# A change to a kernel

A Trainium2 kernel in raw Bass. Each change is traced through the code before it is run; then its result is given, and at the end why.

## The inputs

From the reference program:

~~~python
kernel_name = 'mk_macaron_d1_jaxref_r8_f1ea65'
~~~

The reference program's inputs, by name, type and shape:

~~~text
L0_attn_x: float32 [16, 512, 128]
L0_attn_w_q: float32 [128, 1024]
L0_attn_w_k: float32 [128, 1024]
L0_attn_w_v: float32 [128, 1024]
L0_attn_w_proj: float32 [1024, 128]
L0_attn_b_proj: float32 [128]
L0_attn_ln_gamma: float32 [128]
L0_attn_ln_beta: float32 [128]
L0_ffn_w_gate: float32 [352, 128]
L0_ffn_w_up: float32 [352, 128]
L0_ffn_w_down: float32 [128, 352]
~~~

## The kernel

This version passes the check below. Parts that the changes do not touch are left out, as marked.

~~~python
from contextlib import ExitStack
import concourse.bass as bass
from concourse import mybir
F32 = mybir.dt.float32
F32R = mybir.dt.float32r
ALU = mybir.AluOpType
ACT = mybir.ActivationFunctionType
AX = mybir.AxisListType
B, S, D = 16, 512, 128
NH, HD = 16, 64
PAIRS = NH // 2
NP = B * PAIRS
FF = 352
T = S // 128
# ... lines 15 to 26 left out
    def sb(self, name, shape, dt=F32):
        return self.ctx.enter_context(self.nc.sbuf_tensor(name, shape, dt))
    def ps(self, name, shape):
        return self.ctx.enter_context(self.nc.psum_tensor(name, shape, F32))
    def sem(self, name):
        return self.ctx.enter_context(self.nc.semaphore(name))
# ... lines 33 to 36 left out
def there(n, count):
    return not isinstance(n, int) or 0 <= n < count
def wait(eng, sem, count):
    if not isinstance(count, int) or count > 0:
        eng.wait_ge(sem, count)
class FirstLayer:
# ... lines 43 to 47 left out
    turn_h, down, add = (10, 12, 14, 15), 16, 17
    mom, scale, apply, turn_xm, xf, y0, beta = 18, 19, 20, 21, 22, 22, 32
class LastLayer:
    lead = -1
    mom, scale, apply, gamma = 14, 16, 17, 18
# ... lines 53 to 56 left out
    turn_h, down, add = (49, 50, 51, 52), 54, 55
def batch_at(layer, slot, b, t):
    c = b + layer.lead - slot // 32
    return [c] if slot % 32 == t and 0 <= c < B else []
# ... lines 61 to 64 left out
def half(n):
    return slice(64 * n, 64 * n + 64)
def tiles(ap):
    return ap.rearrange("p (t d) -> p t d", t=T)
def each_tile(ap):
    return ap[:, :].rearrange("p (o d) -> p o d", o=1).broadcast_to([128, T, D])
class Norm:
# ... lines 72 to 85 left out
    def moments(self, nc, dve, c, src):
        v = nc.vector
        for t in range(T):
            ins = v.bn_stats(self.stats[:, t, :], src[:, t * D:(t + 1) * D])
        ins.then_inc(self.s_stats, 1)
        dve.wait_ge(self.s_stats, c + 1)
        v.scalar_tensor_tensor(self.mean[:, :], self.stats[:, :, 1], -1.0, self.stats[:, :, 4], ALU.mult, ALU.subtract)
        for t in range(T):
            ins = v.bn_aggr(self.mv[:, t, :], self.stats[:, t, :])
        ins.then_inc(self.s_mom, 1)
        dve.wait_ge(self.s_mom, c + 1)
        v.tensor_scalar(self.mean[:, :], self.mean[:, :], 0.5, None, ALU.mult)
        v.tensor_scalar(self.var[:, :], self.mv[:, :, 1], self.eps, None, ALU.add).then_inc(self.s_var, 1)
    def scales(self, nc, pool, neg_half, c):
        g = nc.gpsimd
        pool.wait_ge(self.s_var, c + 1)
        g.tensor_tensor(self.rstd[:, :], self.var[:, :], neg_half[:, 0:T], ALU.pow).then_inc(self.s_rstd, 1)
        pool.wait_ge(self.s_rstd, c + 1)
        g.tensor_tensor(self.off[:, :], self.mean[:, :], self.rstd[:, :], ALU.mult).then_inc(self.s_off, 1)
    def apply(self, nc, act, c, dst, src):
        act.wait_ge(self.s_off, c + 1)
        for t in range(T):
            ins = nc.scalar.activation(dst[:, t * D:(t + 1) * D], src[:, t * D:(t + 1) * D], ACT.Identity,
                                       scale=self.rstd[:, t:t + 1], bias=self.off[:, t:t + 1])
        ins.then_inc(self.s_out, 1)
class Quant:
    def __init__(self, mem, name, n):
        self.amax, self.scale, self.tie, self.inv = (
            mem.sb(f"{name}_{k}", [128, n]) for k in ("amax", "scale", "tie", "inv"))
# ... lines 115 to 122 left out
    def maxima(self, nc, dve, c, val, b):
# ... lines 124 to 127 left out
        v.tensor_scalar(self.scale[:, b], self.amax[:, b], -SIXTH, -1e-12, ALU.mult, ALU.min).then_inc(self.s_scales, 1)
        dve.wait_ge(self.s_scales, c + 1)
        v.reciprocal(self.inv[:, b], self.tie[:, b]).then_inc(self.s_inv, 1)
    def divide(self, nc, pool, c, val, b):
        pool.wait_ge(self.s_inv, c + 1)
        nc.gpsimd.tensor_tensor(blocks(val), blocks(val), per_block(self.inv[:, b], b.stop - b.start),
                                ALU.mult).then_inc(self.s_scaled, 1)
    def magics(self, nc, act, c, magic, val):
        act.wait_ge(self.s_scaled, c + 1)
        nc.scalar.activation(magic, val, ACT.Abs, scale=STEPS).then_inc(self.s_magic, 1)
    def round(self, nc, dve, c, magic, val):
        dve.wait_ge(self.s_magic, c + 1)
        nc.vector.scalar_tensor_tensor(val, magic, LEAST, val, ALU.max, ALU.add).then_inc(self.s_added, 1)
        dve.wait_ge(self.s_added, c + 1)
        nc.vector.scalar_tensor_tensor(val, magic, LEAST, val, ALU.max, ALU.subtract).then_inc(self.s_grid, 1)
    def rescale(self, nc, pool, c, val, b):
        pool.wait_ge(self.s_grid, c + 1)
        nc.gpsimd.tensor_tensor(blocks(val), blocks(val), per_block(self.scale[:, b], b.stop - b.start),
                                ALU.mult).then_inc(self.s_quant, 1)
class Ffn:
# ... lines 148 to 154 stand in the diff
        self.hqT = mem.sb(f"{name}hqT", [128, FT, S])
        self.pF = mem.ps(f"{name}pF", [128, S])
        self.qx = Quant(mem, f"{name}qx", T * XB)
        self.qh = Quant(mem, f"{name}qh", T * HB)
        self.s_xqT_ps = mem.sem(f"{name}s_xqT_ps")
        self.s_xqT = mem.sem(f"{name}s_xqT")
# ... lines 161 to 178 left out
    def pe_turn(self, dst, src):
        return self.nc.tensor.transpose(dst, src, self.ident[:, :])
    def pe_x(self, pe, c):
        pe.wait_ge(self.qx.s_quant, c + 1)
        for t in range(T):
            ins = self.pe_turn(self.pF[:, t * D:(t + 1) * D], self.xn[:, t * D:(t + 1) * D])
        ins.then_inc(self.s_xqT_ps, 1)
    def pe_gate(self, pe, c, k):
# ... lines 187 to 190 left out
        for n in range(2):
            ins = self.nc.tensor.matmul(self.bank(c, k)[half(n), 0:FF], self.xqT[:, k * 128 + 64 * n:k * 128 + 64 * n + 64],
                                        self.wguT[:, 0, 0:FF], start=True, stop=True)
        ins.then_inc(self.s_gate, 1)
    def pe_up(self, pe, c, k):
# ... lines 196 to 201 left out
        for n in range(2):
            ins = self.nc.tensor.matmul(self.bank(c, k)[half(n), 0:FF], self.xqT[:, k * 128 + 64 * n:k * 128 + 64 * n + 64],
                                        self.wguT[:, 1, 0:FF], start=True, stop=True)
        ins.then_inc(self.s_up, 1)
    def pe_h(self, pe, c, k):
# ... lines 207 to 212 left out
        row = self.row(k)
        for ch in range(FT):
            f0 = min(ch * 128, FF - 128)
            ins = self.nc.tensor.transpose(self.pF[:, ch * 128:(ch + 1) * 128], row[:, f0:f0 + 128], self.ident[:, :])
        ins.then_inc(self.s_hT_ps, 1)
    def pe_down(self, pe, c):
        pe.wait_ge(self.s_hT, 4 * c + 4)
        for t in range(T):
            for ch in range(FT):
                for n in range(2):
                    ins = self.nc.tensor.matmul(self.pF[half(n), t * D:(t + 1) * D],
                                                self.hqT[:, ch, t * 128 + 64 * n:t * 128 + 64 * n + 64],
                                                self.wdT[:, ch, :], start=ch == 0, stop=ch == FT - 1)
        ins.then_inc(self.s_down, 1)
    def act_x(self, act, c):
        act.wait_ge(self.s_xqT_ps, c + 1)
        self.nc.scalar.activation(self.xqT[:, :], self.pF[:, :], ACT.Copy).then_inc(self.s_xqT, 1)
    def act_tanh(self, act, c, k):
        act.wait_ge(self.s_gate, 4 * c + k + 1)
        self.nc.scalar.activation(self.row(k), self.bank(c, k)[:, 0:FF], ACT.Tanh, scale=0.5).then_inc(self.s_tanh, 1)
    def act_h(self, act, c, k):
        act.wait_ge(self.s_hT_ps, 4 * c + k + 1)
        self.nc.scalar.activation(self.hqT[:, :, k * 128:(k + 1) * 128],
                                  self.pF[:, 0:FP].rearrange("p (c k) -> p c k", c=FT), ACT.Copy).then_inc(self.s_hT, 1)
# ... lines 237 to 240 left out
    def dve_silu(self, dve, c, k):
        dve.wait_ge(self.s_tanh, 4 * c + k + 1)
        self.nc.vector.scalar_tensor_tensor(self.row(k), self.row(k), 1.0, self.bank(c, k)[:, 0:FF],
                                            ALU.add, ALU.mult).then_inc(self.s_silu, 1)
    def dve_h(self, dve, c, k):
        dve.wait_ge(self.s_up, 4 * c + k + 1)
        self.nc.vector.scalar_tensor_tensor(self.row(k), self.row(k), 0.5, self.bank(c, k)[:, 0:FF],
                                            ALU.mult, ALU.mult).then_inc(self.s_h, 1)
# ... lines 249 to 265 left out
def make_program(nc, x_in, w_q, w_k, w_v, w_proj, b_proj, gamma_in, beta_in, w_gate, w_up, w_down, out):
    v, a, g, pe_ = nc.vector, nc.scalar, nc.gpsimd, nc.tensor
    x_g = x_in.rearrange("b (t p) d -> b p t d", p=128)
    out_g = out.rearrange("b (t p) d -> b p t d", p=128)
    KT = S // 128
    GP = 4
    ROUNDS = KT * (NP // GP)
    SCALE = float(HD) ** -0.5
    NW = FT * FP
    def steps(eng, body):
# ... lines 276 to 290 stand in the diff
        neg_half = m.sb("neg_half", [128, T])
        gamma = m.sb("gamma", [128, D])
        beta = m.sb("beta", [128, D])
# ... lines 294 to 300 stand in the diff
        sel = m.sb("sel", [128, 2, 128], F32R)
        xin = m.sb("xin", [128, T * D])
# ... lines 303 to 318 stand in the diff
        REC = m.sb("REC", [128, 4, 4])
        RC = m.sb("RC", [128, 2, 4, 4], F32R)
        RROW = m.sb("RROW", [128, S], F32R)
        nmax = [m.sb(f"nmax{i}", [128, 2, KT], F32R) for i in range(2)]
        pS = m.ps("pS", [128, 2, S])
        pX = m.ps("pX", [128, 2, S])
        pO = m.ps("pO", [128, S])
        pM = m.ps("pM", [128, S])
        F = Ffn(nc, m, "F", ident, wguT, wdT, 0)
        L = Ffn(nc, m, "L", ident, wguT, wdT, 1)
        F.spare, F.alone = (F.pF, pO, pM, pS[:, 0, :]), 0
        L.spare, L.alone = (L.pF, pO, pM, pS[:, 0, :]), B - 1
        norm_x = Norm(m, "nx", 1e-5)
        norm_x1 = Norm(m, "nx1", 1e-5)
        norm_y = Norm(m, "ny", 1e-6)
        norm_x2 = Norm(m, "nx2", 1e-5)
        s_ident = m.sem("s_ident")
        s_const = m.sem("s_const")
# ... lines 337 to 342 stand in the diff
        s_one = m.sem("s_one")
        s_zero = m.sem("s_zero")
        s_ones = m.sem("s_ones")
        s_x = m.sem("s_x")
        s_x1 = m.sem("s_x1")
# ... lines 348 to 360 stand in the diff
        s_va = m.sem("s_va")
        s_qlo = m.sem("s_qlo")
        s_klo = m.sem("s_klo")
        s_xs = m.sem("s_xs")
        s_max = m.sem("s_max")
        s_sh = m.sem("s_sh")
# ... lines 367 to 370 left out
        s_ot = m.sem("s_ot")
        s_l = m.sem("s_l")
        s_lrow = m.sem("s_lrow")
        s_lc = m.sem("s_lc")
        s_rec = m.sem("s_rec")
        s_rhi = m.sem("s_rhi")
        s_rlo = m.sem("s_rlo")
        s_rrow = m.sem("s_rrow")
        s_rb = m.sem("s_rb")
# ... lines 380 to 385 stand in the diff
                wraw = L.h[:, 0:NW].rearrange("p (k f) -> p k f", k=3)
                sp.dma_start(tiles(xin[:, :]), x_g[0]).then_inc(s_x, 16)
                sp.wait_ge(s_pad, 1)
                for k, w in enumerate((w_gate, w_up)):
                    sp.dma_start(wraw[:, k, 0:256].rearrange("p (t d) -> p t d", t=2),
                                 w[0:256, :].rearrange("(t p) d -> p t d", p=128)).then_inc(s_wraw, 16)
# ... lines 392 to 399 stand in the diff
                sp.wait_ge(s_ones, 5)
                def body(b, p, bpar):
                    i = PAIRS * b + p
                    new = 1 - p % 2
                    if p % 2 == 1 and there(i - 2, NP):
                        sp.wait_ge(s_rlo, i // 2)
                        for j in range(4):
                            for hl in range(2):
                                r = 4 * hl + j
                                sp.dma_start(RROW[r:r + 1, :].bitcast(F32), RC[:, hl, j, :].bitcast(F32)).then_inc(s_rrow, 16)
                    if there(i + 1, NP):
                        sp.wait_ge(s_max, 4 * (i + 2))
                        for hd in range(2):
                            sp.dma_start(SH[new][64 * hd:64 * hd + 1, :].bitcast(F32),
                                         nmax[new][:, hd, :].bitcast(F32)).then_inc(s_sh, 16)
                    if p == 4 and there(b + 2, B) and there(b + 1, B):
                        sp.wait_ge(s_x1, b + 2)
                        sp.dma_start(tiles(xin[:, :]), x_g[b + 2]).then_inc(s_x, 16)
                    if p == 6 and there(b - 2, B):
                        sp.wait_ge(s_res, b - 1)
                        sp.dma_start(out_g[b - 2], tiles(X2[b % 2][:, :])).then_inc(s_out, 16)
                    if p % 2 == 0 and there(i - 1, NP):
                        sp.wait_ge(s_lrow, i // 2)
                        for j in range(4):
                            sp.dma_start(LC[:, j, :], LROW[32 * j:32 * j + 1, :]).then_inc(s_lc, 16)
                steps(sp, body)
                sp.wait_ge(s_out, 16 * B)
            @block.gpsimd
            def _(pool):
                g.memset(L.h[:, 0:NW], 0.0).then_inc(s_pad, 1)
# ... lines 430 to 434 left out
                g.memset(ones[:, :], 1.0).then_inc(s_one, 1)
                pool.wait_ge(s_one, 1)
# ... lines 437 to 442 left out
                def first_ffn(b, t):
                    for c, k in parts_at(FirstLayer, FirstLayer.divide_h, b, t):
                        F.pool_divide_h(pool, c, k)
                    for c, k in parts_at(FirstLayer, FirstLayer.rescale_h, b, t):
                        F.pool_rescale_h(pool, c, k)
                    for c in batch_at(FirstLayer, FirstLayer.scale, b, t):
                        norm_x1.scales(nc, pool, neg_half, c)
# ... lines 450 to 456 stand in the diff
                                        ALU.add).then_inc(s_x1b, 1)
                    for c in batch_at(FirstLayer, FirstLayer.scale_x, b, t):
                        if c > 0:
                            norm_x.scales(nc, pool, neg_half, c)
                    for c in batch_at(FirstLayer, FirstLayer.divide_x, b, t):
                        if c > 0:
                            F.pool_divide_x(pool, c)
                    for c in batch_at(FirstLayer, FirstLayer.rescale_x, b, t):
                        if c > 0:
                            F.pool_rescale_x(pool, c)
                def last_ffn(b, t):
                    for c, k in parts_at(LastLayer, LastLayer.divide_h, b, t):
                        L.pool_divide_h(pool, c, k)
                    for c, k in parts_at(LastLayer, LastLayer.rescale_h, b, t):
                        L.pool_rescale_h(pool, c, k)
                    for c in batch_at(LastLayer, LastLayer.scale, b, t):
                        norm_y.scales(nc, pool, neg_half, c)
# ... lines 474 to 483 stand in the diff
                        L.pool_divide_x(pool, c)
                    for c in batch_at(LastLayer, LastLayer.rescale_x, b, t):
                        L.pool_rescale_x(pool, c)
                def body(b, p, bpar):
                    i = PAIRS * b + p
                    par = p % 2
                    for s in range(KT):
                        if s == 0 and p % 2 == 1 and there(i - 2, NP):
                            pool.wait_ge(s_rec, i // 2)
                            wait(pool, s_rrow, 128 * (i // 2 - 1))
                            g.tensor_tensor(RC[:, 0, :, :], REC[:, :, :],
                                            ones[:, 0:16].rearrange("p (h t) -> p h t", h=4), ALU.mult).then_inc(s_rhi, 1)
                            pool.wait_ge(s_rhi, i // 2)
                            g.tensor_tensor(RC[:, 1, :, :], REC[:, :, :], RC[:, 0, :, :].bitcast(F32),
                                            ALU.subtract).then_inc(s_rlo, 1)
                        first_ffn(b, 4 * p + s)
                        last_ffn(b, 4 * p + s)
                        if s == 1 and there(i, NP):
                            pool.wait_ge(s_exp, 4 * i + 2)
                            wait(pool, s_l, (i - 3) // 2 + 1)
                            for hd in range(2):
                                ins = g.tensor_tensor(ES[i % 3][:, hd, :], E[0][:, hd, :], E[1][:, hd, :], ALU.add)
                            ins.then_inc(s_add, 1)
                        if s > 1 and there(i, NP):
                            pool.wait_ge(s_exp, 4 * i + s + 1)
                            pool.wait_ge(s_add, 3 * i + s - 1)
                            for hd in range(2):
                                ins = g.tensor_tensor(ES[i % 3][:, hd, :], ES[i % 3][:, hd, :], E[s][:, hd, :], ALU.add)
                            ins.then_inc(s_add, 1)
                steps(pool, body)
            @block.scalar
            def _(act):
# ... lines 516 to 518 left out
                for k in range(3):
                    act.wait_ge(s_wT_ps, k + 1)
                    src = (pO, pM, pX[:, 0, :])[k]
                    dst = wguT[:, k, :] if k < 2 else wdT[:, :, :].rearrange("p t d -> p (t d)")
                    a.activation(dst, src[:, 0:FP], ACT.Copy, scale=1.0 if k < 2 else 0.5).then_inc(s_wT, 1)
                def first_ffn_psum(b, t):
                    for c in batch_at(FirstLayer, FirstLayer.turn_x + 1, b, t):
                        F.act_x(act, c)
                    for c, k in parts_behind(FirstLayer, FirstLayer.gate, b, t):
                        F.act_tanh(act, c, k)
                    for c, k in parts_behind(FirstLayer, FirstLayer.turn_h, b, t):
# ... lines 530 to 536 stand in the diff
                    for c, k in parts_behind(LastLayer, LastLayer.gate, b, t):
                        L.act_tanh(act, c, k)
                    for c, k in parts_behind(LastLayer, LastLayer.turn_h, b, t):
                        L.act_h(act, c, k)
# ... lines 541 to 549 stand in the diff
                    for c in batch_at(FirstLayer, FirstLayer.magic_x, b, t):
                        if c > 0:
                            F.act_magic_x(act, c)
                def last_ffn(b, t):
# ... lines 554 to 560 stand in the diff
                        L.act_magic_x(act, c)
                def body(b, p, bpar):
                    i = PAIRS * b + p
                    for s in range(KT):
                        t = 4 * p + s
                        first_ffn_psum(b, t)
                        last_ffn_psum(b, t)
                        if there(i, NP):
                            act.wait_ge(s_scores, 4 * i + s + 1)
                            wait(act, s_pv, 4 * i - 3 + s)
                            wait(act, s_add, 3 * i - 2 + max(s - 1, 0))
# ... lines 572 to 591 stand in the diff
                        last_ffn(b, t)
                steps(act, body)
            @block.vector
            def _(dve):
                for i in range(2):
                    v.memset(SH[i][:, :].bitcast(F32), 0.0)
                v.memset(RROW[:, :].bitcast(F32), 0.0)
                v.memset(onesr[:, :].bitcast(F32), 1.0).then_inc(s_ones, 1)
# ... lines 600 to 602 left out
                for j in range(2):
                    for hd in range(2):
                        r = 2 * j + hd
                        v.tensor_tensor(sel[0:8, j, half(hd)], ident[0:8, r:r + 1].broadcast_to([8, 64]),
                                        ident[0:8, 4 + r:5 + r].broadcast_to([8, 64]), ALU.add).then_inc(s_ones, 1)
# ... lines 608 to 615 left out
                def maxima(x, px, t):
                    if there(x, NP):
                        dve.wait_ge(s_xs, 4 * x + t + 1)
                        if t == 0:
                            wait(dve, s_sh, 32 * (x - 1))
                        v.tensor_reduce(nmax[px % 2][:, :, t:t + 1], pX[:, :, :], AX.X, ALU.max,
                                        negate=True).then_inc(s_max, 1)
                def first_ffn_psum(b, t):
# ... lines 624 to 627 left out
                    for c in batch_at(FirstLayer, FirstLayer.add, b, t):
                        dve.wait_ge(F.s_down, c + 1)
                        v.tensor_tensor(X1[c % 3][:, :], F.pF[:, :], xin[:, :], ALU.add).then_inc(s_x1, 1)
                def last_ffn_psum(b, t):
                    for c, k in parts_behind(LastLayer, LastLayer.gate, b, t):
                        L.dve_silu(dve, c, k)
                    for c, k in parts_behind(LastLayer, LastLayer.up, b, t):
                        L.dve_h(dve, c, k)
                    for c in batch_at(LastLayer, LastLayer.add, b, t):
# ... lines 637 to 642 stand in the diff
                        F.dve_round_h(dve, c, k)
                    for c in batch_at(FirstLayer, FirstLayer.mom, b, t):
                        dve.wait_ge(s_x1, c + 1)
                        norm_x1.moments(nc, dve, c, X1[c % 3])
                    for c in batch_at(FirstLayer, FirstLayer.mom_x, b, t):
                        if c > 0:
# ... lines 649 to 657 left out
                def last_ffn(b, t):
                    for c, k in parts_at(LastLayer, LastLayer.max_h, b, t):
                        L.dve_max_h(dve, c, k)
                    for c, k in parts_at(LastLayer, LastLayer.round_h, b, t):
                        L.dve_round_h(dve, c, k)
                    for c in batch_at(LastLayer, LastLayer.mom, b, t):
                        dve.wait_ge(s_yacc, PAIRS // 2 * (c + 1))
                        norm_y.moments(nc, dve, c, Yacc[c % 2])
# ... lines 666 to 676 stand in the diff
                    for c in batch_at(LastLayer, LastLayer.max_x, b, t):
                        dve.wait_ge(norm_x2.s_out, c + 1)
                        L.dve_max_x(dve, c)
                    for c in batch_at(LastLayer, LastLayer.round_x, b, t):
                        L.dve_round_x(dve, c)
                def body(b, p, bpar):
                    i = PAIRS * b + p
                    par = p % 2
                    for s in range(KT):
                        t = 4 * p + s
                        if s == 0 and p % 2 == 1 and there(i - 2, NP):
                            dve.wait_ge(s_lc, 64 * (i // 2))
                            v.reciprocal(REC[:, :, :], LC[:, :, :]).then_inc(s_rec, 1)
# ... lines 690 to 709 stand in the diff
                            dve.wait_ge(s_proj, (i - 3) // 2)
                            dve.wait_ge(s_y0, bo + 1)
                            wait(dve, s_yacc, (i - 5) // 2)
                            v.tensor_tensor(Yacc[yp][:, :], pX[:, 0, :], Yacc[yp][:, :], ALU.add).then_inc(s_yacc, 1)
                        first_ffn(b, t)
# ... lines 715 to 717 left out
            def _(pe):
                pe.wait_ge(s_ident, 3)
                pe.wait_ge(L.qh.s_quant, 1)
                for k in range(3):
                    dst = (pO, pM, pX[:, 0, :])[k]
# ... lines 723 to 733 stand in the diff
                        pe.wait_ge(s_qlo, i + 1)
# ... lines 735 to 741 stand in the diff
                            ins = pe_.matmul(pS[:, hd, :], lhs, qq[half(hd), :], start=n == 0, stop=n == 3)
                    ins.then_inc(s_scores, 1)
                def for_maxima(x, px, t):
                    if there(x, NP):
                        if t == 0:
# ... lines 747 to 753 stand in the diff
                        ins.then_inc(s_xs, 1)
                def times_v(i, p, kt):
                    if there(i, NP):
                        of, j = (p // GP) % 2, p % GP
                        if j == 0:
# ... lines 759 to 764 stand in the diff
                            ins = pe_.matmul(pO[half(hd), :], VA[of][:, kt, j * 128 + 64 * hd:j * 128 + 64 * hd + 64],
                                             E[kt][:, hd, :], start=kt == 0, stop=kt == KT - 1)
                        ins.then_inc(s_pv, 1)
# ... lines 768 to 774 stand in the diff
                            ins = pe_.matmul(pM[r:r + 32, :], ones[:, 0:32], ES[(i - 2 + j) % 3][:, hd, :], start=True, stop=True)
                    ins.then_inc(s_l, 1)
                def project(i, p):
                    po = (p - 5) % PAIRS
                    pe.wait_ge(s_norm, i - 3)
                    pe.wait_ge(s_max, 4 * min(i + 2, NP))
                    wait(pe, s_yacc, (i - 5) // 2)
                    for t in range(T):
                        for j in range(2):
                            for n in range(2):
                                ins = pe_.matmul(pX[half(n), 0, t * 128:(t + 1) * 128],
                                                 ON[j][:, t * 128 + 64 * n:t * 128 + 64 * n + 64], wp[:, po + j, :],
                                                 start=j == 0, stop=j == 1)
# ... lines 788 to 794 stand in the diff
                            pe.wait_ge(s_wT, 3)
                        F.pe_gate(pe, c, k)
                    for c, k in parts_at(FirstLayer, FirstLayer.up, b, t):
                        F.pe_up(pe, c, k)
                    for c, k in parts_at(FirstLayer, FirstLayer.turn_h, b, t):
                        F.pe_h(pe, c, k)
                    for c in batch_at(FirstLayer, FirstLayer.down, b, t):
                        F.pe_down(pe, c)
                    for c in batch_at(FirstLayer, FirstLayer.turn_xm, b, t):
# ... lines 804 to 810 stand in the diff
                        wait(pe, s_res, c)
                        L.pe_x(pe, c)
                    for c, k in parts_at(LastLayer, LastLayer.gate, b, t):
                        L.pe_gate(pe, c, k)
                    for c, k in parts_at(LastLayer, LastLayer.up, b, t):
                        L.pe_up(pe, c, k)
                    for c, k in parts_at(LastLayer, LastLayer.turn_h, b, t):
                        L.pe_h(pe, c, k)
                    for c in batch_at(LastLayer, LastLayer.down, b, t):
# ... lines 820 to 857 stand in the diff
                            project(i, p)
# ... lines 859 to 876 stand in the diff
        "L0_attn_ln_gamma", "L0_attn_ln_beta", "L0_ffn_w_gate", "L0_ffn_w_up", "L0_ffn_w_down"]
def kernel(**inputs):
    import numpy as _np
    import concourse.bacc as _bacc
    from concourse import mybir as _mybir
# ... lines 882 to 892 left out
~~~

## The check

Each version is built for the chip and then run in the instruction-level simulator with its race detector on. The run must end, and the outputs must be finite and agree with the reference within bounds. A version can fail by a data race, a semaphore race, a deadlock, NaN or inf, wrong values, a read of memory that it has not written, or a refusal by the build. The simulator fills memory that was never written with NaN and refuses most reads of bytes that still belong to an earlier tile.

## Change 1, to the kernel above

~~~diff
--- before.py
+++ after.py
@@ -148,7 +148,6 @@
     def __init__(self, nc, mem, name, ident, wguT, wdT, w0):
         self.nc, self.ident, self.wguT, self.wdT, self.w0 = nc, ident, wguT, wdT, w0
         self.xn = mem.sb(f"{name}xn", [128, T * D])
-        self.xm = mem.sb(f"{name}xm", [128, T * D])
         self.xqT = mem.sb(f"{name}xqT", [128, S])
         self.h = mem.sb(f"{name}h", [128, T * FF])
         self.mag = mem.sb(f"{name}mag", [128, T * FF])
@@ -276,15 +275,14 @@
         for b in range(-2, B + 2):
             for p in range(PAIRS):
                 body(b, p, b % 2)
+    def v_place(r):
+        c, k = r // 8, r % 8
+        p, s = ((-2, 0), (-1, 0), (0, 0), (0, 3), (1, 0), (2, 0), (3, 0), (4, 0))[k]
+        return PAIRS * c + p, 3 if c == 0 and k < 2 else s
     def rounds_at(i, s):
-        if s == 2:
-            return {-1: (0,), 0: (2,)}.get(i, ())
-        if s == 3:
-            return (1,) if i == -1 else (i + 3,) if 0 <= i < ROUNDS - 3 else ()
-        return ()
-    def round_place(i, p, bpar, r):
-        k = r if r < 4 else p + 3
-        return k % 4, (k // 4) % 2, (bpar if k < 8 else 1 - bpar) if k >= 3 else 0
+        return [r for r in range(max(i - 8, 0), min(i + 9, ROUNDS)) if v_place(r) == (i, s)]
+    def rounds_until(i, s):
+        return sum(v_place(r) <= (i, s) for r in range(ROUNDS))
     with ExitStack() as scope:
         m = Mem(nc, scope)
         ident = m.sb("ident", [128, 128])
@@ -294,7 +292,8 @@
         bproj = m.sb("bproj", [128, D])
         wguT = m.sb("wguT", [128, 2, FP])
         wdT = m.sb("wdT", [128, FT, D])
-        w_raw = m.sb("w_raw", [128, 3, NH * HD])
+        wv = m.sb("wv", [128, NH * HD])
+        W = [m.sb(f"W{k}", [128, 2, NH * HD], F32R) for k in ("hi", "lo")]
         wp = m.sb("wp", [128, PAIRS, D])
         ones = m.sb("ones", [128, 128])
         onesr = m.sb("onesr", [128, 128], F32R)
@@ -303,16 +302,17 @@
         X1 = [m.sb(f"X1{i}", [128, T * D]) for i in range(3)]
         Yacc = [m.sb(f"Yacc{i}", [128, T * D]) for i in range(2)]
         X2 = [m.sb(f"X2{i}", [128, T * D]) for i in range(2)]
-        xf = [m.sb(f"xf{i}", [128, S]) for i in range(2)]
-        QH = [m.sb(f"QH{i}", [128, S], F32R) for i in range(4)]
-        QL = [m.sb(f"QL{i}", [128, S], F32R) for i in range(4)]
-        KH = [m.sb(f"KH{i}", [128, S], F32R) for i in range(4)]
-        KL = [m.sb(f"KL{i}", [128, S], F32R) for i in range(4)]
+        xf = m.sb("xf", [128, S])
+        xs = [m.sb(f"xs{k}", [128, S], F32R) for k in ("hi", "lo")]
+        QH = [m.sb(f"QH{i}", [128, S], F32R) for i in range(3)]
+        QL = [m.sb(f"QL{i}", [128, S], F32R) for i in range(3)]
+        KH = [m.sb(f"KH{i}", [128, S], F32R) for i in range(3)]
+        KL = [m.sb(f"KL{i}", [128, S], F32R) for i in range(3)]
         SH = [m.sb(f"SH{i}", [128, S], F32R) for i in range(2)]
         VA = [m.sb(f"VA{i}", [128, KT, S]) for i in range(2)]
         E = [m.sb(f"E{kt}", [128, 2, S]) for kt in range(KT)]
         ES = [m.sb(f"ES{i}", [128, 2, S]) for i in range(3)]
-        OT = [m.sb(f"OT{i}", [128, S]) for i in range(4)]
+        OT = [m.sb(f"OT{i}", [128, S]) for i in range(3)]
         ON = [m.sb(f"ON{i}", [128, S]) for i in range(2)]
         LROW = m.sb("LROW", [128, S])
         LC = m.sb("LC", [128, 4, 4])
@@ -337,6 +337,8 @@
         s_wraw = m.sem("s_wraw")
         s_raw = m.sem("s_raw")
         s_pad = m.sem("s_pad")
+        s_whi = m.sem("s_whi")
+        s_wlo = m.sem("s_wlo")
         s_wT_ps = m.sem("s_wT_ps")
         s_wT = m.sem("s_wT")
         s_wp = m.sem("s_wp")
@@ -348,13 +350,14 @@
         s_x1b = m.sem("s_x1b")
         s_xmT_ps = m.sem("s_xmT_ps")
         s_xf = m.sem("s_xf")
+        s_xlo = m.sem("s_xlo")
         s_y0 = m.sem("s_y0")
         s_gam = m.sem("s_gam")
         s_x2 = m.sem("s_x2")
         s_res = m.sem("s_res")
         s_out = m.sem("s_out")
-        s_q = m.sem("s_q")
-        s_k = m.sem("s_k")
+        s_side = m.sem("s_side")
+        s_qk = m.sem("s_qk")
         s_v = m.sem("s_v")
         s_qhi = m.sem("s_qhi")
         s_khi = m.sem("s_khi")
@@ -380,6 +383,7 @@
         s_norm = m.sem("s_norm")
         s_proj = m.sem("s_proj")
         s_yacc = m.sem("s_yacc")
+        raw = [E[k][:, :, :].rearrange("p h n -> p (h n)") for k in range(2)]
         with nc.Block() as block:
             @block.sync
             def _(sp):
@@ -392,8 +396,8 @@
                     sp.dma_start(wraw[0:FF - 256, k, 256:384], w[256:FF, :]).then_inc(s_wraw, 16)
                 sp.dma_start(wraw[:, 2, 0:256], w_down[:, 0:256]).then_inc(s_wraw, 16)
                 sp.dma_start(wraw[:, 2, 256 + FP - FF:FP], w_down[:, 256:FF]).then_inc(s_wraw, 16)
-                for k, w in enumerate((w_q, w_k, w_v)):
-                    sp.dma_start(w_raw[:, k, :], w).then_inc(s_raw, 16)
+                for dst, w in ((raw[0], w_q), (raw[1], w_k), (wv[:, :], w_v)):
+                    sp.dma_start(dst, w).then_inc(s_raw, 16)
                 sp.dma_start(wp[:, :, :], w_proj.rearrange("(j p) d -> p j d", p=128)).then_inc(s_wp, 16)
                 for dst, src in ((gamma, gamma_in), (beta, beta_in), (bproj, b_proj)):
                     sp.dma_start(dst[:, :], src.rearrange("(a d) -> a d", a=1).broadcast_to([128, D])).then_inc(s_const, 16)
@@ -450,7 +454,7 @@
                     for c in batch_at(FirstLayer, FirstLayer.y0, b, t):
                         pool.wait_ge(norm_x1.s_out, c + 1)
                         wait(pool, norm_y.s_out, c - 1)
-                        g.tensor_tensor(tiles(Yacc[c % 2][:, :]), tiles(F.xm[:, :]), each_tile(bproj),
+                        g.tensor_tensor(tiles(Yacc[c % 2][:, :]), tiles(F.xn[:, :]), each_tile(bproj),
                                         ALU.add).then_inc(s_y0, 1)
                     for c in batch_at(FirstLayer, FirstLayer.beta, b, t):
                         g.tensor_tensor(tiles(X1[c % 3][:, :]), tiles(X1[c % 3][:, :]), each_tile(beta),
@@ -474,10 +478,10 @@
                     for c in batch_at(LastLayer, LastLayer.gamma, b, t):
                         if c < B - 1:
                             pool.wait_ge(norm_y.s_out, c + 1)
-                            g.tensor_tensor(tiles(L.xm[:, :]), tiles(L.xm[:, :]), each_tile(gamma), ALU.mult).then_inc(s_gam, 1)
+                            g.tensor_tensor(tiles(L.xn[:, :]), tiles(L.xn[:, :]), each_tile(gamma), ALU.mult).then_inc(s_gam, 1)
                             pool.wait_ge(s_gam, c + 1)
                             wait(pool, s_out, 16 * (c - 1))
-                            g.tensor_tensor(X2[c % 2][:, :], L.xm[:, :], X1[c % 3][:, :], ALU.add).then_inc(s_x2, 1)
+                            g.tensor_tensor(X2[c % 2][:, :], L.xn[:, :], X1[c % 3][:, :], ALU.add).then_inc(s_x2, 1)
                     for c in batch_at(LastLayer, LastLayer.scale_x, b, t):
                         norm_x2.scales(nc, pool, neg_half, c)
                     for c in batch_at(LastLayer, LastLayer.divide_x, b, t):
@@ -530,7 +534,8 @@
                         F.act_h(act, c, k)
                     for c in batch_at(FirstLayer, FirstLayer.xf, b, t):
                         act.wait_ge(s_xmT_ps, c + 1)
-                        a.activation(xf[c % 2][:, :], F.pF[:, :], ACT.Copy).then_inc(s_xf, 1)
+                        a.activation(xs[0][:, :], F.pF[:, :], ACT.Copy)
+                        a.activation(xf[:, :], F.pF[:, :], ACT.Copy).then_inc(s_xf, 1)
                 def last_ffn_psum(b, t):
                     for c in batch_at(LastLayer, LastLayer.turn_x + 1, b, t):
                         L.act_x(act, c)
@@ -541,9 +546,14 @@
                 def first_ffn(b, t):
                     for c, k in parts_at(FirstLayer, FirstLayer.magic_h, b, t):
                         F.act_magic_h(act, c, k)
+                    for c in batch_at(FirstLayer, FirstLayer.down, b, t):
+                        if c == 0:
+                            act.wait_ge(s_raw, 48)
+                            for k in range(2):
+                                a.activation(W[0][:, k, :], raw[k], ACT.Copy).then_inc(s_whi, 1)
                     for c in batch_at(FirstLayer, FirstLayer.apply, b, t):
                         wait(act, s_y0, c)
-                        norm_x1.apply(nc, act, c, F.xm, X1[c % 3])
+                        norm_x1.apply(nc, act, c, F.xn, X1[c % 3])
                     for c in batch_at(FirstLayer, FirstLayer.apply_x, b, t):
                         if c > 0:
                             norm_x.apply(nc, act, c, F.xn, xin)
@@ -554,7 +564,7 @@
                     for c, k in parts_at(LastLayer, LastLayer.magic_h, b, t):
                         L.act_magic_h(act, c, k)
                     for c in batch_at(LastLayer, LastLayer.apply, b, t):
-                        norm_y.apply(nc, act, c, L.xm, Yacc[c % 2])
+                        norm_y.apply(nc, act, c, L.xn, Yacc[c % 2])
                     for c in batch_at(LastLayer, LastLayer.apply_x, b, t):
                         norm_x2.apply(nc, act, c, L.xn, X2[c % 2])
                     for c in batch_at(LastLayer, LastLayer.magic_x, b, t):
@@ -572,20 +582,18 @@
                             a.activation(E[s][:, :, :], pS[:, :, :], ACT.Exp).then_inc(s_exp, 1)
                         if s == 0 and there(i - 1, NP):
                             act.wait_ge(s_pv, 4 * i)
-                            wait(act, s_norm, i - 4)
-                            a.activation(OT[(p - 1) % 4][:, :], pO[:, :], ACT.Copy).then_inc(s_ot, 1)
-                        if s == 0 and there(i + 2, NP):
-                            act.wait_ge(s_q, i + 3)
-                            a.activation(QH[(p + 2) % 4][:, :], pM[:, :], ACT.Copy, scale=SCALE).then_inc(s_qhi, 1)
+                            wait(act, s_norm, i - 3)
+                            a.activation(OT[(i - 1) % 3][:, :], pO[:, :], ACT.Copy).then_inc(s_ot, 1)
                         if s == 1 and there(i + 2, NP):
-                            act.wait_ge(s_k, i + 3)
-                            a.activation(KH[(p + 2) % 4][:, :], pM[:, :], ACT.Copy).then_inc(s_khi, 1)
+                            act.wait_ge(s_qk, i + 3)
+                            a.activation(QH[(i + 2) % 3][:, :], pM[:, :], ACT.Copy, scale=SCALE).then_inc(s_qhi, 1)
+                            a.activation(KH[(i + 2) % 3][:, :], pO[:, :], ACT.Copy).then_inc(s_khi, 1)
                         if s == 2 and p % 2 == 0 and there(i - 1, NP):
                             act.wait_ge(s_l, i // 2)
                             wait(act, s_lc, 64 * (i // 2 - 1))
                             a.activation(LROW[:, :], pM[:, :], ACT.Copy).then_inc(s_lrow, 1)
                         for r in rounds_at(i, s):
-                            kt, of, _ = round_place(i, p, bpar, r)
+                            kt, of = r % 4, (r // 4) % 2
                             act.wait_ge(s_v, r + 1)
                             a.activation(VA[of][:, kt, :], pM[:, :], ACT.Copy).then_inc(s_va, 1)
                         first_ffn(b, t)
@@ -637,6 +645,14 @@
                         dve.wait_ge(L.s_down, c + 1)
                         v.tensor_tensor(X2[c % 2][:, :], L.pF[:, :], X2[c % 2][:, :], ALU.add).then_inc(s_res, 1)
                 def first_ffn(b, t):
+                    for c in batch_at(FirstLayer, FirstLayer.xf, b, t):
+                        dve.wait_ge(s_xf, c + 1)
+                        v.tensor_tensor(xs[1][:, :], F.pF[:, :], xs[0][:, :].bitcast(F32), ALU.subtract).then_inc(s_xlo, 1)
+                    for c in batch_at(FirstLayer, FirstLayer.down, b, t):
+                        if c == 0:
+                            for k in range(2):
+                                dve.wait_ge(s_whi, k + 1)
+                                v.tensor_tensor(W[1][:, k, :], raw[k], W[0][:, k, :].bitcast(F32), ALU.subtract).then_inc(s_wlo, 1)
                     for c, k in parts_at(FirstLayer, FirstLayer.max_h, b, t):
                         F.dve_max_h(dve, c, k)
                     for c, k in parts_at(FirstLayer, FirstLayer.round_h, b, t):
@@ -666,11 +682,11 @@
                     for c in batch_at(LastLayer, LastLayer.gamma, b, t):
                         if c == B - 1:
                             dve.wait_ge(norm_y.s_out, c + 1)
-                            v.tensor_tensor(tiles(L.xm[:, :]), tiles(L.xm[:, :]), each_tile(gamma), ALU.mult).then_inc(s_gam, 1)
+                            v.tensor_tensor(tiles(L.xn[:, :]), tiles(L.xn[:, :]), each_tile(gamma), ALU.mult).then_inc(s_gam, 1)
                             dve.wait_ge(s_gam, c + 1)
                             dve.wait_ge(s_x1b, c + 1)
                             wait(dve, s_out, 16 * (c - 1))
-                            v.tensor_tensor(X2[c % 2][:, :], L.xm[:, :], X1[c % 3][:, :], ALU.add).then_inc(s_x2, 1)
+                            v.tensor_tensor(X2[c % 2][:, :], L.xn[:, :], X1[c % 3][:, :], ALU.add).then_inc(s_x2, 1)
                     for c in batch_at(LastLayer, LastLayer.mom_x, b, t):
                         dve.wait_ge(s_x2, c + 1)
                         norm_x2.moments(nc, dve, c, X2[c % 2])
@@ -690,20 +706,19 @@
                         if s == 3 and there(i - 3, NP):
                             dve.wait_ge(s_rb, i - 2)
                             wait(dve, s_proj, (i - 3) // 2)
-                            v.tensor_tensor(ON[(p - 3) % 2][:, :], OT[(p - 3) % 4][:, :], pM[:, :], ALU.mult).then_inc(s_norm, 1)
+                            v.tensor_tensor(ON[(p - 3) % 2][:, :], OT[(i - 3) % 3][:, :], pM[:, :], ALU.mult).then_inc(s_norm, 1)
                         first_ffn_psum(b, t)
                         last_ffn_psum(b, t)
                         if s < 2:
                             maxima(i + 1, p + 1, s + 2)
                         else:
                             maxima(i + 2, p, s - 2)
-                        if s == 0 and there(i + 2, NP):
+                        if s == 1 and there(i + 2, NP):
                             dve.wait_ge(s_qhi, i + 3)
-                            v.scalar_tensor_tensor(QL[(p + 2) % 4][:, :], pM[:, :], SCALE, QH[(p + 2) % 4][:, :].bitcast(F32),
+                            v.scalar_tensor_tensor(QL[(i + 2) % 3][:, :], pM[:, :], SCALE, QH[(i + 2) % 3][:, :].bitcast(F32),
                                                    ALU.mult, ALU.subtract).then_inc(s_qlo, 1)
-                        if s == 1 and there(i + 2, NP):
                             dve.wait_ge(s_khi, i + 3)
-                            v.scalar_tensor_tensor(KL[(p + 2) % 4][:, :], pM[:, :], 1.0, KH[(p + 2) % 4][:, :].bitcast(F32),
+                            v.scalar_tensor_tensor(KL[(i + 2) % 3][:, :], pO[:, :], 1.0, KH[(i + 2) % 3][:, :].bitcast(F32),
                                                    ALU.mult, ALU.subtract).then_inc(s_klo, 1)
                         if s == 1 and p % 2 == 1 and there(i - 4, NP):
                             bo, yp = (b, bpar) if p >= 4 else (b - 1, 1 - bpar)
@@ -723,11 +738,16 @@
                     for ch in range(FT):
                         ins = F.pe_turn(dst[:, ch * 128:(ch + 1) * 128], L.h[:, k * FP + ch * 128:k * FP + (ch + 1) * 128])
                     ins.then_inc(s_wT_ps, 1)
-                def per_head(k, p, x):
-                    for hd in range(2):
-                        ins = pe_.matmul(pM[half(hd), :], w_raw[:, k, p * 128 + 64 * hd:p * 128 + 64 * hd + 64], x,
-                                         start=True, stop=True)
-                    return ins
+                def query_key(i, p, turn):
+                    cols = slice(p * 128, p * 128 + 128)
+                    if turn == 1:
+                        pe.wait_ge(s_side, i + 1)
+                    for n, (w, x) in enumerate(((0, 0), (0, 1), (1, 0))):
+                        for side in range(2):
+                            k = (side + turn) % 2
+                            ins = pe_.matmul((pM, pO)[k][:, :], W[w][half(side), k, cols], xs[x][half(side), :],
+                                             start=turn == 0 and n == 0, stop=turn == 1 and n == 2)
+                    ins.then_inc(s_side if turn == 0 else s_qk, 1)
                 def scores(i, p, kt):
                     cols = slice(kt * 128, kt * 128 + 128)
                     if kt == 0:
@@ -735,7 +755,7 @@
                         pe.wait_ge(s_klo, i + 1)
                         pe.wait_ge(s_sh, 32 * (i + 1))
                     wait(pe, s_exp, 4 * i + kt)
-                    f = p % 4
+                    f = i % 3
                     for n, (kk, qq) in enumerate(((KH[f], QH[f]), (KH[f], QL[f]), (KL[f], QH[f]), (onesr, SH[p % 2]))):
                         for hd in range(2):
                             lhs = kk[half(hd), :] if n == 3 else kk[half(hd), cols]
@@ -747,7 +767,7 @@
                             pe.wait_ge(s_khi, x + 1)
                             wait(pe, s_yacc, (x - 5) // 2)
                         wait(pe, s_max, 4 * x + t)
-                        f = px % 4
+                        f = x % 3
                         for hd in range(2):
                             ins = pe_.matmul(pX[:, hd, :], QH[f][half(hd), :].rearrange("p (q t) -> p t q", t=KT)[:, t, :], KH[f][half(hd), :],
                                              start=True, stop=True)
@@ -759,6 +779,7 @@
                             pe.wait_ge(s_va, i + kt + 1)
                         if kt == 0:
                             wait(pe, s_ot, i)
+                            pe.wait_ge(s_klo, min(i + 3, NP))
                         if not there(i + 1, NP):
                             pe.wait_ge(s_exp, 4 * i + kt + 1)
                         for hd in range(2):
@@ -768,7 +789,7 @@
                 def row_sums(i):
                     pe.wait_ge(s_add, 3 * i)
                     wait(pe, s_norm, min(i - 3, NP))
-                    pe.wait_ge(s_klo, min(i + 3, NP))
+                    pe.wait_ge(s_qlo, min(i + 3, NP))
                     for j in range(2):
                         for hd in range(2):
                             r = 32 * (2 * j + hd)
@@ -788,7 +809,7 @@
                     ins.then_inc(s_proj, 1)
                 def first_ffn(b, t):
                     for c in batch_at(FirstLayer, FirstLayer.turn_x, b, t):
-                        wait(pe, s_xf, c)
+                        wait(pe, s_xlo, c)
                         F.pe_x(pe, c)
                     for c, k in parts_at(FirstLayer, FirstLayer.gate, b, t):
                         if c == 0 and k == 0:
@@ -804,7 +825,7 @@
                         pe.wait_ge(norm_x1.s_out, c + 1)
                         pe.wait_ge(s_x1, c + 1)
                         for n in range(T):
-                            ins = F.pe_turn(F.pF[:, n * D:(n + 1) * D], F.xm[:, n * D:(n + 1) * D])
+                            ins = F.pe_turn(F.pF[:, n * D:(n + 1) * D], F.xn[:, n * D:(n + 1) * D])
                         ins.then_inc(s_xmT_ps, 1)
                 def last_ffn(b, t):
                     for c in batch_at(LastLayer, LastLayer.turn_x, b, t):
@@ -820,38 +841,39 @@
                         L.pe_down(pe, c)
                 def body(b, p, bpar):
                     i = PAIRS * b + p
-                    x = xf[bpar if p + 2 < PAIRS else 1 - bpar][:, :]
-                    p2 = (p + 2) % PAIRS
                     for s in range(KT):
                         if there(i, NP):
                             scores(i, p, s)
                         if s == 3 and there(i - 3, NP):
                             pe.wait_ge(s_rrow, 128 * ((i - 1) // 2))
                             pe.wait_ge(s_lrow, min(i, NP) // 2)
-                            pe.wait_ge(s_klo, min(i + 3, NP))
+                            pe.wait_ge(s_qlo, min(i + 3, NP))
                             wait(pe, s_norm, i - 3)
                             pe_.matmul(pM[:, :], sel[0:64, (i - 3) % 2, :], RROW[0:64, :], start=True, stop=True).then_inc(s_rb, 1)
+                        if s == 1 and there(i + 2, NP):
+                            if p == 6:
+                                pe.wait_ge(s_xlo, b + 2)
+                            if i == -2:
+                                pe.wait_ge(s_wlo, 2)
+                                pe.wait_ge(s_wp, 16)
+                                pe.wait_ge(s_ones, 5)
+                                pe.wait_ge(s_one, 1)
+                            wait(pe, s_va, rounds_until(i, 0))
+                            wait(pe, s_ot, i)
+                            query_key(i + 2, (p + 2) % PAIRS, 0)
                         if s < 2:
                             for_maxima(i + 1, p + 1, s + 2)
                         else:
                             for_maxima(i + 2, p + 2, s - 2)
+                        if s == 1 and there(i + 2, NP):
+                            query_key(i + 2, (p + 2) % PAIRS, 1)
                         if s == 0:
                             times_v(i - 1, (p - 1) % PAIRS, KT - 1)
-                        else:
-                            times_v(i, p, s - 1)
-                        if s == 0 and there(i + 2, NP):
-                            if p == 6:
-                                pe.wait_ge(s_xf, b + 2)
-                            if i == -2:
-                                pe.wait_ge(s_raw, 48)
-                                pe.wait_ge(s_wp, 16)
-                                pe.wait_ge(s_ones, 5)
-                                pe.wait_ge(s_one, 1)
-                            wait(pe, s_va, min(i + 3, ROUNDS) if i > 0 else 2 if i == 0 else 0)
-                            per_head(0, p2, x).then_inc(s_q, 1)
-                        if s == 1 and there(i + 2, NP):
-                            pe.wait_ge(s_qlo, i + 3)
-                            per_head(1, p2, x).then_inc(s_k, 1)
+                        if s == 2:
+                            times_v(i, p, 0)
+                            times_v(i, p, 1)
+                        if s == 3:
+                            times_v(i, p, 2)
                         first_ffn(b, 4 * p + s)
                         last_ffn(b, 4 * p + s)
                         if s == 1 and p % 2 == 1 and there(i - 4, NP):
@@ -859,18 +881,17 @@
                         if s == 2 and p % 2 == 0 and there(i - 1, NP):
                             row_sums(i)
                         for r in rounds_at(i, s):
-                            kt, of, xb = round_place(i, p, bpar, r)
-                            pe.wait_ge(s_klo, min(i + 3, NP))
+                            kt, of = r % 4, (r // 4) % 2
                             wait(pe, s_va, r)
-                            if there(i - 3, NP):
-                                pe.wait_ge(s_norm, i - 2)
-                            elif i == 2:
+                            pe.wait_ge(s_qlo, i + 3 if s == 3 else i + 2)
+                            wait(pe, s_norm, i - 2 if s == 3 else i - 3)
+                            if i == 3:
                                 pe.wait_ge(s_lrow, 1)
-                            if p == 5:
+                            if p == 6:
                                 pe.wait_ge(s_xf, b + 2)
                             for n in range(2):
-                                ins = pe_.matmul(pM[half(n), :], xf[xb][:, kt * 128 + 64 * n:kt * 128 + 64 * n + 64],
-                                                 w_raw[:, 2, of * S:of * S + S], start=True, stop=True)
+                                ins = pe_.matmul(pM[half(n), :], xf[:, kt * 128 + 64 * n:kt * 128 + 64 * n + 64],
+                                                 wv[:, of * S:of * S + S], start=True, stop=True)
                             ins.then_inc(s_v, 1)
                 steps(pe, body)
 _INS = ["L0_attn_x", "L0_attn_w_q", "L0_attn_w_k", "L0_attn_w_v", "L0_attn_w_proj", "L0_attn_b_proj",
~~~

### Trace

1. In diff order:
 - `xm` goes; xn takes its uses.
 - `v_place`, `rounds_at` and `rounds_until` replace `round_place`.
 - `w_raw` becomes `wv` plus F32R `W` hi/lo. `xf` becomes single and `xs` hi/lo is added. QH, QL, KH, KL and OT drop from 4 to 3.
 - Semaphores s_whi, s_wlo, s_xlo, s_side and s_qk are added; s_q and s_k go.
 - w_q and w_k are staged in E[0] and E[1].
 - ACT writes xs[0], xf and W[0]; DVE writes xs[1] and W[1].
 - Q now lands in pM and K in pO, both at s=1. The ring index becomes i%3.
 - PE gains `query_key`, `times_v` moves, and the V rounds and pM waits change.

2. Space per partition: xm −4096, weights 20480−12288=+8192, xf −2048, xs +4096, twelve-tile rings −8192, OT −2048. The net is −4096 bytes, so there is no new pressure.

3. Weight staging. E[k] holds 2·512=1024 floats, the width of w_q. SP loads it with s_raw to 48. ACT waits 48, writes W[0] for k=0,1, and DVE waits s_whi k+1 before subtracting. PE waits `s_wlo` 2 at i=-2, so wv is covered through that chain too. Does exp overwrite raw early? Exp at i=0 needs scores, which follow the PE wait. Could DVE stall ahead of ACT at slot 16? The last turn_h slot is 15 and PE's `down` is slot 16, so the quantising of c=0 does not depend on the DVE work behind this wait. Closed.

4. xf/xs timing. Slot 22 is p=5, s=2. The waits `s_xf, b+2` and `s_xlo, b+2` at p=6 fit c=b+1 written there; the lead itself is left out. The last query of batch b runs at p=5, s=1, and ACT waits s_qk i+3 there before slot 22. DVE's xs[1] write follows s_xf. The last V round of a batch is k=7 at p=4, s=0, and ACT has waited s_v for it. The next batch's k=0 is at p=6, with the s_xf wait. The ACT pair on pF increments only on its second instruction; the Trainium skill's PSUM page describes ScalarE as strict FIFO, so DVE reading pF and xs[0] after s_xf is ordered. PE's next F.pF use, turn_x, waits s_xlo c. Closed.

5. xm folded into xn. In F, the earlier reader of xn is pe_x; act_x waits s_xqT_ps before ACT reaches slot 20. turn_xm reads xn and ACT waits s_xmT_ps at slot 22. Pool's y0 reads it at slot 22, then norm_x.scales for the next batch sits below it in pool code, and norm_x.apply waits s_off. The slot numbers of scale_x and apply_x are left out. The xin reload follows s_x1 from slot 17, which is consistent with their lying after 22, but that spacing is not printed. In L: apply writes xn, gamma multiplies, s_x2 is raised, norm_x2 moments wait s_x2, and its apply then writes xn. That chain closes it for both pool and DVE at c=B-1.

6. Matmul maths. Turn 0: side 0 writes pM (k=0), side 1 writes pO (k=1), both started at n=0. Turn 1: side 0 writes pO, side 1 writes pM, start=False, stop at n=2. Each bank gets both 64-row halves of hi·hi, hi·lo and lo·hi. Can different row tiles hit one bank together? The PSUM page says that collides. Within a turn the halves use different banks; between turns PE waits s_side i+1, raised by turn 0's last matmul (pair 0 gives 1). The for_maxima between them writes only pX, so neither group's bits are cleared. The omitted lo·lo term is of second order.

7. pO lifetime. times_v(i-1,3) at s=0, ACT copies OT, PE waits s_ot i, query at s=1, ACT KH, DVE KL, then times_v(i,0) at s=2 waits s_klo i+3. At i=-1 no times_v has run: what orders DVE's KL read of pair 0 before the pO rewrite? for_maxima(0,1) at (-2,3) waits s_max 1, raised by maxima(0,0) at DVE s=2, behind KL. At i=0, for_maxima(1,1) waits s_max 5, raised behind KL of pair 1. Closed.

8. pM lifetime. v_place gives r=0 (-2,3), 1 (-1,3), 2 (0,0), 3 (0,3), 4 (1,0), 7 (4,0), 8 (6,0), 11 (8,3), 127 (124,0). `rounds_at` searches i-8..i+8, which contains i+2 and i+3. `rounds_until(-1,0)`=1, correct. row_sums waits s_qlo i+3; rb waits s_lrow and s_norm i-3; V at s=3 waits s_norm i-2. V at s=0 waits s_norm i-3, and the extra s_lrow wait at i=3 covers row_sums of i=2. At i=5, 13, ... there is no V at s=0, so does the query overwrite rb's result before DVE's norm at (i-1,3)? for_maxima(i+1,2) at s=0 waits s_max 4i+6, raised by maxima(i+1,1), which stands after norm on the FIFO DVE. The suspicion closes.

9. Rings of three. QH[(i+2)%3] replaces pair i-1, whose scores ended at (i-1,3); s_qk i+3 is a later PE completion. QL and KL follow s_qhi and s_khi. OT[(i-1)%3] replaces pair i-4; ACT waits s_norm i-3, exactly its count. DVE's norm index agrees.

10. times_v. At s=2, scores(i,2) has waited s_exp 4i+2, covering E[0] and E[1]. At s=3, 4i+3 covers E[2]. The last pair uses its explicit s_exp wait. Pair 0 needs s_va 1,2 at s=2, 3 at s=3 and 4 at (1,0): rounds at (-2,3), (-1,3), (0,0), (0,3) precede. VA[1] is rewritten from 8c+1, after ACT's s_pv 4i at i=8c. Exp at s=3 needs s_pv 4i, given at PE s=0.

11. Deadlock at s=1: PE finishes scores, turn 0, for_maxima 3, turn 1. ACT's s_qk and DVE's s_xs need only these. The s_max wait of turn 0's neighbour comes from DVE s=0. Project needs maxima(i+1,3), which stands ahead of QL and KL. V at (8c,3) needs norm, which needs the rb issued before it. No cycle appears.

12. The forecast is a pass. The riskiest access is the pM rewrite at i≡5 mod 8, closed by s_max 4i+6; the pO rewrite at i=-1 is closed similarly. What remains open is the unprinted slot spacing around F.xn.

Verdict before the run: it passes the check (chance of passing: 77 in 100).

### Result

The version passed the check. It also gave the right result on a Trainium2 chip.

## Why change 1 passed

A near version failed with a data race:

~~~text
PsumBankConflict: PSUM bank conflict (core 0): PE WRITE(pO) and the earlier PE WRITE(pO) both use PSUM bank 4, partitions 0-31, and nothing orders them: the earlier instruction is PE instruction #75 and engine PE is only synchronized with PE instructions through #69. PSUM collision: two Tensor Engine matmuls from different row tiles (stationary operands at SBUF partitions 64 and 0, tiling mode 64x128) write the same PSUM bank quadrant (partitions 0-127 and 0-127) without ordering. The PE array runs different row tiles of one tiling mode concurrently; on trn2 this is NRT error 1004 (PSUM_COLLISION) at 4 or more fp32 columns per matmul and silently wrong sums at 1-2 columns.
[cut]
~~~

From that version to this one:

~~~diff
--- before.py
+++ after.py
@@ -357,4 +357,5 @@
         s_res = m.sem("s_res")
         s_out = m.sem("s_out")
+        s_side = m.sem("s_side")
         s_qk = m.sem("s_qk")
         s_v = m.sem("s_v")
@@ -738,13 +739,14 @@
                         ins = F.pe_turn(dst[:, ch * 128:(ch + 1) * 128], L.h[:, k * FP + ch * 128:k * FP + (ch + 1) * 128])
                     ins.then_inc(s_wT_ps, 1)
-                def query_key(p):
+                def query_key(i, p, turn):
                     cols = slice(p * 128, p * 128 + 128)
-                    for turn in range(2):
-                        for n, (w, x) in enumerate(((0, 0), (0, 1), (1, 0))):
-                            for side in range(2):
-                                k = (side + turn) % 2
-                                ins = pe_.matmul((pM, pO)[k][:, :], W[w][half(side), k, cols], xs[x][half(side), :],
-                                                 start=turn == 0 and n == 0, stop=turn == 1 and n == 2)
-                    return ins
+                    if turn == 1:
+                        pe.wait_ge(s_side, i + 1)
+                    for n, (w, x) in enumerate(((0, 0), (0, 1), (1, 0))):
+                        for side in range(2):
+                            k = (side + turn) % 2
+                            ins = pe_.matmul((pM, pO)[k][:, :], W[w][half(side), k, cols], xs[x][half(side), :],
+                                             start=turn == 0 and n == 0, stop=turn == 1 and n == 2)
+                    ins.then_inc(s_side if turn == 0 else s_qk, 1)
                 def scores(i, p, kt):
                     cols = slice(kt * 128, kt * 128 + 128)
@@ -849,8 +851,4 @@
                             wait(pe, s_norm, i - 3)
                             pe_.matmul(pM[:, :], sel[0:64, (i - 3) % 2, :], RROW[0:64, :], start=True, stop=True).then_inc(s_rb, 1)
-                        if s < 2:
-                            for_maxima(i + 1, p + 1, s + 2)
-                        else:
-                            for_maxima(i + 2, p + 2, s - 2)
                         if s == 1 and there(i + 2, NP):
                             if p == 6:
@@ -863,5 +861,11 @@
                             wait(pe, s_va, rounds_until(i, 0))
                             wait(pe, s_ot, i)
-                            query_key((p + 2) % PAIRS).then_inc(s_qk, 1)
+                            query_key(i + 2, (p + 2) % PAIRS, 0)
+                        if s < 2:
+                            for_maxima(i + 1, p + 1, s + 2)
+                        else:
+                            for_maxima(i + 2, p + 2, s - 2)
+                        if s == 1 and there(i + 2, NP):
+                            query_key(i + 2, (p + 2) % PAIRS, 1)
                         if s == 0:
                             times_v(i - 1, (p - 1) % PAIRS, KT - 1)
~~~

The weak point is `query_key`. Each result bank sums both 64-row halves, so different row tiles must write `pM` and `pO`. The PSUM page says different row tiles may not access one bank at the same time, and software must synchronise them.

Within a turn, `k = (side + turn) % 2` keeps each side in its own bank. Turn 0 has side 1 (partition 64) in `pO`; turn 1 begins with side 0 in `pO`. PE waits `s_side, i + 1` between them, raised by turn 0's last matmul: 1 for pair 0. The accumulation survives because the interposed `for_maxima` writes only `pX`.

The near version looped over both turns with no wait. Its message names `pO`, stationary operands at partitions 64 and 0, and PE synchronised only through #69 while the earlier write is #75. Turn 0 has six matmuls, so #75 is likely its last one and the refused write turn 1's first. The separating lines are `s_side` and its wait. Placing `for_maxima` between the turns likely fills the wait; it is not shown to order anything itself.

The deciding rule is in the PSUM page and the message. This version passed and was right on the chip; the near version on a chip: not run.

The trace in hindsight. The forecast was right. Step 6 decided it: it asked whether different row tiles hit one bank together and closed this with `s_side i+1`, which is exactly what the near version lacked.



Step 5 rests on left-out slots for F's `scale_x` and `apply_x`, as step 12 admits; the pass settles that doubt for this version. Step 4 infers from strict FIFO that the second ACT copy's increment also covers the first; the page gives queue order, and the completion is inferred. Step 12 names the `pM` rewrite at i≡5 mod 8 as riskiest, closed by `s_max` 4i+6; that count holds.

To carry over. When a change sums matmuls from different 64-row halves into one PSUM bank, check that a semaphore raised by the earlier half's last matmul or by a later matmul is waited on, or that an explicit drain stands, before the other half writes that bank, since PE queue order does not order row tiles.
